# Gated per-token head attention followed by a top-2 mixture of experts

A Trainium2 kernel in Tile, and a series of changes to it. Each change is traced through the code, then its result is given.

The kernel takes 8,192 tokens in nine groups and, for each group, applies a layer norm, lets each of 16 heads attend to the context heads at or before it, and adds the gated result to `x`. It then routes each token to two of eight experts: rows are scattered to DRAM (`xs`), multiplied in pairs of 128-row blocks, scattered to `ys`, and added back by accumulating DMAs, beside a shared expert. Apart from the set-up of constants, every operation is first recorded by `Recorder.add`, which finds `deps` from per-buffer logs of keyed reads and writes, and puts each later user of a buffer `behind` the operation that opened it. `R.order` then plays the operations on five modelled engines, opening tiles of a tag in `turn` order unless the tag is in `ANYHOW`, and the code is emitted by modelled start time. `manual_schedule` keeps that order on PE, DVE, ACT and SP, manual dependencies order POOL, and the framework adds the semaphores.

## The inputs

The reference program's inputs, by name, type and shape:

~~~text
x: float32 [128, 64, 128]
ctx_1024: float32 [128, 64, 128]
g_xattn: float32 [1]
g_ffn: float32 [1]
L0_ffn_router_w: float32 [8, 128]
L0_ffn_experts_bias: float32 [8]
L0_ffn_w1: float32 [8, 128, 256]
L0_ffn_w3: float32 [8, 128, 256]
L0_ffn_w2: float32 [8, 256, 128]
L0_ffn_sw1: float32 [1, 128, 256]
L0_ffn_sw3: float32 [1, 128, 256]
L0_ffn_sw2: float32 [1, 256, 128]
~~~

## The kernel

This version passes the check below.

~~~python
import math
from contextlib import ExitStack
import concourse.bass as bass
import concourse.tile as tile
from concourse import mybir
from concourse.masks import make_identity
from concourse._compat import with_exitstack
FP = mybir.dt.float32
I32 = mybir.dt.int32
AF = mybir.ActivationFunctionType
ALU = mybir.AluOpType
AX = mybir.AxisListType
ENG = mybir.EngineType
PSUM = bass.MemoryType.PSUM
DRAM = bass.MemoryType.DRAM
SYNC = mybir.DependencyInfo(mybir.DependencyClass.Sync, mybir.DependencyReason.DATA)
ORDER = mybir.DependencyInfo(mybir.DependencyClass.NoSync, mybir.DependencyReason.DATA)
P = 128
D = 128
H = 256
HC = H // P
E = 8
K = 2
NH = 16
HD = D // NH
EPS = 1e-5
LOWEST = -3e38
STAGES = [[4, 8, 8, 8], [8, 8, 8], [8, 4]]
JS = [j for s in STAGES for j in s]
NG = len(JS)
JM = max(JS)
JH = 4
SQ = [8, 4, 2, 1]
PAIRS = {s: NH // (2 * s) * s * s for s in SQ}
OFF = {8: 0, 4: 64, 2: 96, 1: 112, 0: 120}
NS = 136
WW = 2 * H + HC * D
NOBODY = 1 << 16
XW = D + 2
PRW = 2048
PE, DVE, ACT, POOL, SP = "PE", "DVE", "ACT", "POOL", "SP"
class Buf:
    def __init__(self, pool, shape, dt, tag, name, bufs):
        self.args, self.tag, self.bufs, self.pool = (shape, dt, name), tag, bufs, pool
        self.tile, self.users, self.log, self.turn = None, [], [], 0
    def get(self):
        if self.tile is None:
            shape, dt, name = self.args
            self.tile = self.pool.tile(shape, dt, tag=self.tag, name=name, bufs=self.bufs)
        return self.tile
class View:
    def __init__(self, buf, path=(), key=None):
        self.buf, self.path, self.key = buf, path, key
    def _with(self, *step):
        return View(self.buf, self.path + (step,), self.key)
    def __getitem__(self, i):
        return self._with("__getitem__", i)
    def rearrange(self, *a, **k):
        return self._with("rearrange", *a, k)
    def unsqueeze(self, i):
        return self._with("unsqueeze", i)
    def to_broadcast(self, s):
        return self._with("to_broadcast", s)
    def bitcast(self, dt):
        return self._with("bitcast", dt)
    def part(self, key):
        return View(self.buf, self.path, key)
    def get(self):
        v = self.buf.get()
        for name, *a in self.path:
            k = a.pop() if a and isinstance(a[-1], dict) else {}
            v = getattr(v, name)(*a, **k)
        return v
def real(v):
    return v.get() if isinstance(v, View) else v
class Op:
    def __init__(self, eng, emit, us, lat, prio, table, size):
        self.eng, self.emit, self.us, self.lat = eng, emit, us, lat
        self.prio, self.table, self.size = prio, table, size
        self.deps, self.behind, self.next, self.new = set(), set(), [], []
        self.ins, self.start, self.end = [], None, None
class Recorder:
    def __init__(self):
        self.ops, self.prio = [], 0.0
    def at(self, prio):
        self.prio = prio
    def add(self, eng, emit, us, r=(), w=(), after=(), behind=(), lat=0.06, table=None, size=0):
        self.prio += 1e-5
        op = Op(eng, emit, us, lat, self.prio, table, size)
        op.deps.update(after)
        op.behind.update(behind)
        for views, writes in ((r, False), (w, True)):
            for v in views:
                if not isinstance(v, View):
                    continue
                log = v.buf.log
                if not v.buf.users:
                    op.new.append(v.buf)
                elif v.buf.users[0] is not op:
                    op.behind.add(v.buf.users[0])
                if not v.buf.users or v.buf.users[-1] is not op:
                    v.buf.users.append(op)
                for key, other, wrote in log:
                    if other is not op and (writes or wrote) and (
                        key is None or v.key is None or key == v.key
                    ):
                        op.deps.add(other)
                log.append((v.key, op, writes))
        self.ops.append(op)
        return op
    def order(self):
        for op in self.ops:
            op.behind -= op.deps
            for d in op.deps | op.behind:
                d.next.append(op)
        todo = {op: len(op.deps) + len(op.behind) for op in self.ops}
        slots = {}
        free = {e: 0.0 for e in (PE, DVE, ACT, POOL, SP)}
        wait = {e: [] for e in free}
        table, wire = None, 0.0
        ready = {op: 0.0 for op in self.ops}
        for op in self.ops:
            if not todo[op]:
                wait[op.eng].append(op)
        done = []
        def opens(op):
            t = 0.0
            for b in op.new:
                held = slots.setdefault(b.tag, [])
                if b.tag not in ANYHOW and b.turn != len(held):
                    return None
                if len(held) >= b.bufs:
                    users = held[-b.bufs].users
                    if any(u.end is None for u in users):
                        return None
                    t = max(t, max(u.end for u in users))
            return t
        while len(done) < len(self.ops):
            first = None
            cands = {}
            for e, ops in wait.items():
                for op in ops:
                    t = opens(op) if op.new else 0.0
                    if t is None:
                        continue
                    t = max(t, ready[op], free[e])
                    cands.setdefault(e, []).append((t, op))
                    if first is None or t < first[0]:
                        first = (t, e)
            assert first is not None, [
                (e, [(o.prio, [b.args[2] for b in o.new]) for o in ops[:4]]) for e, ops in wait.items()
            ]
            t0, e = first
            def rank(c):
                t, op = c
                switch = op.table is not None and table is not None and op.table != table
                return op.prio + (0.3 if switch else 0.0)
            t, op = min((c for c in cands[e] if c[0] <= t0 + LOOK.get(e, 0.0)), key=rank)
            wait[e].remove(op)
            us = op.us
            if op.table is not None:
                us += 1.3 if op.table != table else 0.0
                table = op.table
            op.start = t
            free[e] = t + us
            op.end = t + us + op.lat
            if op.size:
                wire = max(wire, t + us) + op.size / WIRE
                op.end = max(op.end, wire + 1.6)
            for b in op.new:
                slots[b.tag].append(b)
            for n in op.next:
                same = n.eng == op.eng and not op.size
                ready[n] = max(ready[n], t + us if same or op in n.behind else op.end)
                todo[n] -= 1
                if not todo[n]:
                    wait[n.eng].append(n)
            done.append(op)
        return sorted(done, key=lambda o: o.start)
WIRE = 290e3
ANYHOW = {"m", "gp", "up", "sg"}
LOOK = {}
@with_exitstack
def kernel_body(
    ctx: ExitStack,
    tc: tile.TileContext,
    x: bass.AP,
    ctx_in: bass.AP,
    g_xattn: bass.AP,
    g_ffn: bass.AP,
    router_w: bass.AP,
    experts_bias: bass.AP,
    w1: bass.AP,
    w3: bass.AP,
    w2: bass.AP,
    sw1: bass.AP,
    sw3: bass.AP,
    sw2: bass.AP,
    out: bass.AP,
):
    nc = tc.nc
    starts = [P * sum(JS[:g]) for g in range(NG)]
    xf = x.rearrange("b l d -> (b l) d")
    cf = ctx_in.rearrange("b l d -> (b l) d")
    of = out.rearrange("b l d -> (b l) d")
    def rows_of(t, g):
        return t[starts[g] : starts[g] + P * JS[g], :].rearrange("(p j) d -> p j d", p=P)
    const = ctx.enter_context(tc.tile_pool(name="const", bufs=1))
    dram = ctx.enter_context(tc.tile_pool(name="dram", bufs=1, space=DRAM))
    sb = ctx.enter_context(tc.tile_pool(name="sb", bufs=2))
    ps = ctx.enter_context(tc.tile_pool(name="ps", bufs=2, space=PSUM))
    R = Recorder()
    counts = {}
    def buf(tag, shape, dt=FP, bufs=2, pool=None):
        counts[tag] = counts.get(tag, 0) + 1
        b = Buf(pool or sb, shape, dt, tag, f"{tag}_{counts[tag] - 1}", bufs)
        b.turn = counts[tag] - 1
        return View(b)
    def psum(tag, shape, bufs):
        return buf(tag, shape, FP, bufs, ps)
    def record(eng, call, us, r, w, **kw):
        box = []
        def emit():
            got = call()
            box.extend(got if isinstance(got, list) else [got])
            return box
        op = R.add(eng, emit, us, r, w, **kw)
        op.ins = box
        return op
    def fixed(eng, handle, base, per):
        class Calls:
            def __getattr__(self, method):
                def call(out, *a, n=0, us=None, table=None, **k):
                    w = [out] + ([k["accum_out"]] if "accum_out" in k else [])
                    r = list(a) + [v for name, v in k.items() if name != "accum_out"]
                    return record(
                        eng,
                        lambda: getattr(handle, method)(
                            real(out), *[real(v) for v in a], **{q: real(v) for q, v in k.items()}
                        ),
                        us if us is not None else base + per * n,
                        r, w, table=table,
                    )
                return call
        return Calls()
    V = fixed(DVE, nc.vector, 0.16, 1.045e-3)
    A = fixed(ACT, nc.scalar, 0.15, 0.88e-3)
    G = fixed(POOL, nc.gpsimd, 0.15, 0.6e-3)
    def matmuls(jobs, us, also=()):
        def call():
            got = []
            for j in jobs:
                o, a, b = (real(v) for v in j[:3])
                if len(j) == 3:
                    got.append(nc.tensor.transpose(o, a, b))
                else:
                    got.append(nc.tensor.matmul(o, a, b, start=j[3], stop=j[4]))
            return got
        return record(
            PE, call, us, [v for j in jobs for v in j[1:3]],
            [j[0] for j in jobs] + list(also), lat=0.25,
        )
    guard = tc.manual_schedule(engines={ENG.PE, ENG.DVE, ENG.Activation, ENG.SP})
    ctx.enter_context(guard)
    xs_ = {g: buf(f"x{g}", [P, JS[g], D], bufs=1) for g in range(NG)}
    ct_ = {}
    def load(g):
        J = JS[g]
        ct_[g] = buf("ct", [P, JM, D], bufs=CT)[:, :J]
        for dst, src in ((xs_[g], xf), (ct_[g], cf)):
            record(
                SP, lambda dst=dst, src=src: nc.sync.dma_start(out=real(dst), in_=rows_of(src, g)),
                0.7, [], [dst], lat=2.0, size=P * J * D * 4, after=started[g - 2 : g - 1] if g > 1 else [],
            )
    started = []
    rw = const.tile([E, D], FP, name="rw")
    nc.scalar.dma_start(out=rw, in_=router_w)
    gx = const.tile([P, 1], FP, name="gx")
    nc.scalar.dma_start(out=gx, in_=g_xattn.partition_broadcast(P))
    gf = const.tile([P, 1], FP, name="gf")
    nc.scalar.dma_start(out=gf, in_=g_ffn.partition_broadcast(P))
    eb = const.tile([P, E], FP, name="eb")
    nc.scalar.dma_start(out=eb, in_=experts_bias.partition_broadcast(P))
    w1s = const.tile([P, H], FP, name="w1s")
    w3s = const.tile([P, H], FP, name="w3s")
    w2s = const.tile([P, HC, D], FP, name="w2s")
    ident = const.tile([P, P], FP, name="ident")
    make_identity(nc, ident)
    mhalf = const.tile([P, JM], FP, name="mhalf")
    nc.gpsimd.memset(mhalf, -0.5)
    ones = const.tile([P, P], FP, name="ones")
    nc.gpsimd.memset(ones, 1.0)
    before = const.tile([P, P], FP, name="before")
    nc.gpsimd.memset(before, 1.0)
    nc.gpsimd.affine_select(
        out=before, in_=before, pattern=[[1, P]], compare_op=ALU.is_gt, fill=0.0,
        base=0, channel_multiplier=-1,
    )
    rank = const.tile([P, E], FP, name="rank")
    for e in range(E):
        nc.gpsimd.memset(rank[:, e : e + 1], float(E - e))
    chain = {}
    for J in sorted(set(JS)):
        chain[J] = const.tile([P, E, K * J + 1], FP, name=f"chain{J}")
        nc.gpsimd.memset(chain[J], 1.0)
        nc.gpsimd.memset(chain[J][:, :, 0:1], 0.0)
    groups, stage_of = [], {}
    for s, js in enumerate(STAGES):
        groups.append(list(range(len(stage_of), len(stage_of) + len(js))))
        for g in groups[s]:
            stage_of[g] = s
    TOK = [P * sum(js) for js in STAGES]
    REG = [t + P for t in TOK]
    nblk = {}
    for s, gs in enumerate(groups):
        had, rows = 0, 0
        for g in gs:
            rows += K * P * JS[g]
            n = rows // P + (E - 1 if g == gs[-1] else 1 - E)
            n = n + n % 2 if g == gs[-1] else n - n % 2
            nblk[g] = max(n - had, 0)
            had += nblk[g]
    NBM = max(nblk.values())
    xs = [dram.tile([E * REG[s], XW], FP, name=f"xs{s}") for s in range(len(STAGES))]
    ys = [dram.tile([K * TOK[s], D], FP, name=f"ys{s}") for s in range(len(STAGES))]
    wall = dram.tile([E, P, WW], FP, name="wall")
    bidx_i = const.tile([P, NBM], I32, name="bidx_i")
    nc.gpsimd.iota(bidx_i, pattern=[[1, NBM]], base=0, channel_multiplier=0)
    pidx_i = const.tile([P, 1], I32, name="pidx_i")
    nc.gpsimd.iota(pidx_i, pattern=[[1, 1]], base=0, channel_multiplier=1)
    zr = const.tile([P, XW], FP, name="zr")
    nc.gpsimd.memset(zr, 0.0)
    nc.gpsimd.memset(zr[:, D + 1 :].bitcast(I32), NOBODY)
    tgx = const.tile([P, 1], FP, name="tgx")
    nc.scalar.activation(tgx, gx, AF.Tanh)
    tgf = const.tile([P, 1], FP, name="tgf")
    nc.scalar.activation(tgf, gf, AF.Tanh)
    htgf = const.tile([P, 1], FP, name="htgf")
    nhtgf = const.tile([P, 1], FP, name="nhtgf")
    rwT = const.tile([P, E], FP, name="rwT")
    bidx = const.tile([P, NBM], FP, name="bidx")
    pidx = const.tile([P, 1], FP, name="pidx")
    eidx = const.tile([P, E], FP, name="eidx")
    eoff, carry0 = {}, {}
    for reg in sorted(set(REG)):
        eoff[reg] = const.tile([P, E], FP, name=f"eoff{reg}")
        carry0[reg] = const.tile([P, E], FP, name=f"carry{reg}")
    def tables():
        got = [
            nc.vector.tensor_scalar(htgf, tgf, 0.5, None, ALU.mult),
            nc.vector.tensor_scalar(nhtgf, tgf, -0.5, None, ALU.mult),
            nc.vector.tensor_copy(bidx, bidx_i),
            nc.vector.tensor_copy(pidx, pidx_i),
            nc.vector.tensor_scalar(eidx, rank, -1.0, float(E), ALU.mult, ALU.add),
        ]
        for reg in eoff:
            got.append(
                nc.vector.tensor_scalar(eoff[reg], eidx, float(reg), float(P), ALU.mult, ALU.add)
            )
            got.append(
                nc.vector.tensor_scalar(
                    carry0[reg], eidx, float(reg // P), 1.0, ALU.mult, ALU.add
                )
            )
        return got
    R.at(-2.0)
    load(0)
    R.at(-1.9)
    load(1)
    R.at(-1.5)
    heads = {}
    for s in range(len(STAGES)):
        heads[s] = record(
            SP,
            lambda s=s: nc.sync.dma_start(
                out=xs[s].rearrange("(e r) w -> r e w", e=E)[:P],
                in_=zr.unsqueeze(1).to_broadcast([P, E, XW]),
            ),
            0.7, [], [], lat=3.0, size=P * E * XW * 4,
        )
    def fetch():
        got = [
            nc.sync.dma_start(out=w1s, in_=sw1[0]),
            nc.sync.dma_start(out=w3s, in_=sw3[0]),
            nc.sync.dma_start(out=w2s, in_=sw2[0].rearrange("(c p) d -> p c d", p=P)),
        ]
        got.append(nc.sync.dma_start(out=wall[:, :, 0:H], in_=w1))
        got.append(nc.sync.dma_start(out=wall[:, :, H : 2 * H], in_=w3))
        for c in range(HC):
            got.append(
                nc.sync.dma_start(
                    out=wall[:, :, 2 * H + c * D : 2 * H + (c + 1) * D],
                    in_=w2[:, c * P : (c + 1) * P, :],
                )
            )
        return got
    fetched = record(SP, fetch, 5.0, [], [], lat=5.0, size=7 * 512 * 1024)
    tabled = record(DVE, tables, 2.5, [], [])
    rwp = psum("m", [P, E], PM)
    matmuls([(rwp, rw, ident[:E, :E])], 0.3)
    rotated = V.tensor_copy(rwT, rwp, us=0.2)
    def stats(dst, src, g, which):
        J = JS[g]
        def t(name):
            return buf(f"{name}{which}", [P, JM])[:, :J]
        sm, nb, ss, rs, mb = t("sm"), t("nb"), t("ss"), t("rs"), t("mb")
        V.tensor_reduce(sm, src, AX.X, ALU.add, n=J * D)
        V.tensor_scalar(nb, sm, -1.0 / (D * math.sqrt(D)), None, ALU.mult, n=J)
        for j in range(J):
            A.activation(
                dst[:, j, :], src[:, j, :], AF.Square, bias=nb[:, j : j + 1],
                scale=1.0 / math.sqrt(D), accum_out=ss[:, j : j + 1], us=0.6,
            )
        G.tensor_scalar(rs, ss, EPS, None, ALU.add, us=0.3)
        G.tensor_tensor(rs, rs, mhalf[:, :J], ALU.pow, us=2.0)
        V.scalar_tensor_tensor(mb, sm, -1.0 / D, rs, ALU.mult, ALU.mult, n=J)
        return rs, mb
    def normed(dst, src, g, rs, mb):
        for j in range(JS[g]):
            A.activation(
                dst[:, j, :], src[:, j, :], AF.Identity,
                bias=mb[:, j : j + 1], scale=rs[:, j : j + 1], us=0.5,
            )
    q_ = {}
    def first_norm(g):
        q_[g] = buf("q", [P, JM, D])[:, : JS[g]]
        r = stats(q_[g], xs_[g], g, "a")
        normed(q_[g], xs_[g], g, *r)
    def halves(t, s):
        v = t.rearrange("p j (t w s d) -> p (j t) w s d", w=2, s=s, d=HD)
        return v[:, :, 1], v[:, :, 0]
    out_of = {}
    def attention(g):
        J = JS[g]
        first = len(R.ops)
        q, ct = q_.pop(g), ct_.pop(g)
        sc = buf("sc", [P, JM * NS])
        qc = {}
        for s in (8, 4, 2):
            qc[s] = buf(f"qc{s}", [P, JM * NH // 2, HD], bufs=1)[:, : J * NH // 2]
            A.copy(
                qc[s].rearrange("p (t s) d -> p t s d", s=s), halves(q, s)[0], n=J * D // 2
            )
        def level(t, s):
            n = PAIRS[s] if s else NH
            return t[:, OFF[s] * J : (OFF[s] + n) * J].part(s)
        def square(t, s):
            return level(t, s).rearrange("p (t q k) -> p t q k", q=s, k=s)
        def products():
            return buf("pr", [P, PRW], bufs=PR)
        def summed(dst, pr, n):
            pr = pr.rearrange("p (n d) -> p n d", d=HD)
            if g not in EARLY:
                V.tensor_reduce(dst, pr, AX.X, ALU.add, n=n * HD)
                return
            acc = psum("m", [P, n], PM)
            matmuls(
                [(acc, ident, pr[:, :, d], d == 0, d == HD - 1) for d in range(HD)],
                1.75e-3 * n * HD,
            )
            A.copy(dst, acc, n=n)
        for s in SQ:
            T = J * NH // (2 * s)
            n = T * s * s
            parts = max(1, n * HD // PRW)
            hi, lo = halves(q, s)[0], halves(ct, s)[1]
            for h in range(parts):
                t0, tn = h * T // parts, T // parts
                a0, an = h * n // parts, n // parts
                pr = products()[:, : an * HD]
                if s > 1:
                    V.tensor_tensor(
                        pr.rearrange("p (a k d) -> p a k d", k=s, d=HD),
                        qc[s][:, t0 * s : (t0 + tn) * s]
                        .unsqueeze(2).to_broadcast([P, tn * s, s, HD]),
                        lo[:, t0 : t0 + tn]
                        .rearrange("p t k d -> p t (k d)")
                        .unsqueeze(2)
                        .to_broadcast([P, tn, s, s * HD]),
                        ALU.mult, n=an * HD,
                    )
                else:
                    V.tensor_tensor(
                        pr.rearrange("p (t d) -> p t d", d=HD), hi[:, :, 0], lo[:, :, 0],
                        ALU.mult, n=an * HD,
                    )
                summed(level(sc, s)[:, a0 : a0 + an], pr, an)
        pr = products()[:, : J * D]
        V.tensor_tensor(
            pr, q.rearrange("p j d -> p (j d)"), ct.rearrange("p j d -> p (j d)"),
            ALU.mult, n=J * D,
        )
        summed(level(sc, 0), pr, J * NH)
        started.append(R.ops[first + 4])
        mx = buf("mx", [P, JM * NH])[:, : J * NH]
        A.copy(mx, level(sc, 0), n=J * NH)
        def late(t, s):
            return t.rearrange("p (t w s) -> p t w s", w=2, s=s)[:, :, 1]
        V.tensor_tensor(
            late(mx, 1), late(mx, 1), level(sc, 1).rearrange("p (t s) -> p t s", s=1), ALU.max,
            n=J * NH // 2,
        )
        for s in (2, 4, 8):
            m = buf(f"mt{s}", [P, JM * NH // 2])[:, : J * NH // 2]
            m = m.rearrange("p (t s) -> p t s", s=s)
            V.tensor_reduce(m, square(sc, s), AX.X, ALU.max, n=J * PAIRS[s])
            V.tensor_tensor(late(mx, s), late(mx, s), m, ALU.max, n=J * NH // 2)
        V.tensor_tensor(level(sc, 0), level(sc, 0), mx, ALU.subtract, n=J * NH)
        for s in (1, 2, 4, 8):
            T = J * NH // (2 * s)
            V.tensor_tensor(
                square(sc, s), square(sc, s),
                late(mx, s).unsqueeze(3).to_broadcast([P, T, s, s]), ALU.subtract,
                n=J * PAIRS[s],
            )
        cut = OFF[4] * J
        A.activation(
            sc[:, cut : NS * J], sc[:, cut : NS * J], AF.Exp, scale=1.0 / math.sqrt(HD),
            n=NS * J - cut, table="exp",
        )
        A.activation(
            sc[:, :cut].part(8), sc[:, :cut].part(8), AF.Exp, scale=1.0 / math.sqrt(HD),
            n=cut, table="exp",
        )
        o = psum("o", [P, JM, D], 1)[:, :J]
        def valued(s, a0, an, t0, tn):
            lo = ct.rearrange("p j (t d) -> p (j t) d", d=HD) if s == 0 else halves(ct, s)[1]
            pv = products()[:, : an * HD]
            wide = level(sc, s)[:, a0 : a0 + an].unsqueeze(2).to_broadcast([P, an, HD])
            if s == 0:
                V.tensor_tensor(
                    pv.rearrange("p (t d) -> p t d", d=HD), wide, lo, ALU.mult, n=an * HD
                )
            else:
                V.tensor_tensor(
                    pv.rearrange("p (a d) -> p a d", d=HD), wide,
                    lo[:, t0 : t0 + tn].rearrange("p t k d -> p t (k d)")
                    .unsqueeze(2).to_broadcast([P, tn, s, s * HD]),
                    ALU.mult, n=an * HD,
                )
            return pv
        pv = valued(0, 0, J * NH, 0, 0)
        matmuls(
            [
                (o[:, h : h + JH, :], ident, pv[:, h * D : (h + JH) * D], True, False)
                for h in range(0, J, JH)
            ],
            0.86 * J // JH,
        )
        sums = buf("sums", [P, JM * NH * 3 // 2])
        half = J * NH // 2
        part = {s: sums[:, i * half : (i + 1) * half].part(s) for i, s in enumerate((2, 4, 8))}
        for s in (2, 4, 8):
            V.tensor_reduce(
                part[s].rearrange("p (t s) -> p t s", s=s), square(sc, s), AX.X, ALU.add,
                n=J * PAIRS[s],
            )
        part[1] = level(sc, 1)
        den = psum("m", [P, JM * NH], PM)[:, : J * NH]
        matmuls(
            [(den, ident, level(sc, 0), True, False)]
            + [
                (late(den, s), ident, part[s].rearrange("p (t s) -> p t s", s=s), False, s == 8)
                for s in (1, 2, 4, 8)
            ],
            1.0,
        )
        rd = buf("rd", [P, JM * NH])[:, : J * NH]
        V.reciprocal(rd, den, us=0.1 + 6.7e-3 * J * NH)
        for s in (1, 2, 4, 8):
            T = J * NH // (2 * s)
            n = T * s * s
            parts = max(1, n * HD // PRW)
            for h in range(parts):
                t0, tn = h * T // parts, T // parts
                a0, an = h * n // parts, n // parts
                pv = valued(s, a0, an, t0, tn)
                pv = pv.rearrange("p (a k d) -> p a k d", k=s, d=HD)
                j0, jn = h * J // parts, J // parts
                for i in range(0, jn, JH):
                    m = min(JH, jn)
                    matmuls(
                        [
                            (
                                o[:, j0 + i : j0 + i + m, :].rearrange(
                                    "p j (t w q d) -> p (j t) w q d", w=2, q=s, d=HD
                                )[:, :, 1],
                                ident,
                                pv[:, i * NH // 2 : (i + m) * NH // 2, k, :].rearrange(
                                    "p (t q) d -> p t q d", q=s
                                ),
                                False,
                                s == 8 and k == s - 1,
                            )
                            for k in range(s)
                        ],
                        0.112 * m * s,
                    )
        out_of[g] = (o, rd)
    last_sums = {}
    puts_by, puts, results = {}, {s: [heads[s]] for s in range(len(STAGES))}, {}
    for s in range(len(STAGES)):
        results[s] = []
    def rest(g, t):
        s = stage_of[g]
        J = JS[g]
        KJ = K * J
        xg = xs_[g]
        o, rd = out_of.pop(g)
        R.at(t - 0.3)
        on = buf("pr", [P, PRW], bufs=PR)[:, : J * D].rearrange("p (j d) -> p j d", d=D)
        V.scalar_tensor_tensor(
            on.rearrange("p j (h d) -> p (j h) d", d=HD),
            o.rearrange("p j (h d) -> p (j h) d", d=HD),
            tgx,
            rd.unsqueeze(2).to_broadcast([P, J * NH, HD]),
            ALU.mult,
            ALU.mult, n=J * D,
        )
        V.tensor_tensor(xg, xg, on, ALU.add, n=J * D)
        xm = buf("xm", [P, K, JM, XW])[:, :, :J]
        for k in range(K):
            ids = xm[:, k, :, D + 1].bitcast(I32).part(("id", k))
            record(
                POOL,
                lambda ids=ids, k=k: nc.gpsimd.iota(
                    real(ids), pattern=[[1, J]],
                    base=k * TOK[s] + starts[g] - starts[groups[s][0]], channel_multiplier=J,
                ),
                0.17, [], [ids],
            )
        xn = xm[:, 0, :, :D].part("x0")
        r = stats(xn, xg, g, "b")
        normed(xn, xg, g, *r)
        xT = buf("xT", [P, JM, P])[:, :J]
        for h in range(0, J, JH):
            tp = psum("m", [P, JH, P], PM)
            matmuls([(tp[:, j, :], xn[:, h + j, :], ident) for j in range(JH)], 0.5)
            A.copy(xT[:, h : h + JH].part(h), tp, n=JH * P)
        A.copy(xm[:, 1, :, :D].part("x1"), xn, n=J * D)
        lp = psum("m", [P, JM, E], PM)[:, :J]
        matmuls([(lp[:, j, :], xT[:, j, :], rwT, True, True) for j in range(J)], 0.23 * J)
        def r8(name):
            return buf(name, [P, JM, E])[:, :J]
        def r1(name):
            return buf(name, [P, JM])[:, :J]
        def wide(t):
            return t.unsqueeze(2).to_broadcast([P, J, E])
        rank_b = rank.unsqueeze(1).to_broadcast([P, J, E])
        lg = r8("lg")
        V.tensor_tensor(lg, lp, eb.unsqueeze(1).to_broadcast([P, J, E]), ALU.add, n=J * E)
        mm = buf("mm", [P, E * (K * JM + 1)])
        mm = mm[:, : E * (KJ + 1)].rearrange("p (e i) -> p e i", e=E)
        hot = mm[:, :, 1:]
        def best(src, k):
            m, eq, rk = r1(f"m{k}"), r8(f"eq{k}"), r1(f"r{k}")
            sel = hot[:, :, k * J : (k + 1) * J].rearrange("p e j -> p j e")
            V.tensor_reduce(m, src, AX.X, ALU.max, n=J * E)
            V.tensor_tensor(eq, src, wide(m), ALU.is_equal, n=J * E)
            V.tensor_tensor(eq, eq, rank_b, ALU.mult, n=J * E)
            V.tensor_reduce(rk, eq, AX.X, ALU.max, n=J * E)
            V.tensor_tensor(sel, wide(rk), rank_b, ALU.is_equal, n=J * E)
            return m, sel
        m1, sel1 = best(lg, 0)
        lg2 = r8("lg2")
        V.scalar_tensor_tensor(lg2, sel1, LOWEST, lg, ALU.mult, ALU.add, n=J * E)
        m2, sel2 = best(lg2, 1)
        df, th = r1("df"), r1("th")
        V.tensor_tensor(df, m1, m2, ALU.subtract, n=J)
        A.activation(th, df, AF.Tanh, scale=0.5, n=J, table="silu")
        V.tensor_scalar(
            xm[:, 0, :, D].part("w0"), th, htgf, htgf, ALU.mult, ALU.add, us=0.29
        )
        V.tensor_scalar(
            xm[:, 1, :, D].part("w1"), th, nhtgf, htgf, ALU.mult, ALU.add, us=0.29
        )
        cs = buf("cs", [P, E * (K * JM + 1)])
        cs = cs[:, : E * (KJ + 1)].rearrange("p (e i) -> p e i", e=E)
        before_it = carry0[REG[s]] if g == groups[s][0] else last_sums[g - 1]
        V.tensor_copy(mm[:, :, 0], before_it, n=E)
        V.tensor_tensor_scan(
            cs.rearrange("p e i -> p (e i)"),
            chain[J].rearrange("p e i -> p (e i)"),
            mm.rearrange("p e i -> p (e i)"),
            0.0,
            ALU.mult,
            ALU.add, us=0.45,
        )
        last_sums[g] = cs[:, :, KJ]
        pos = psum("m", [P, E * K * JM], PM)[:, : E * KJ]
        pos = pos.rearrange("p (e i) -> p e i", e=E)
        matmuls(
            [(pos, before, hot, True, False), (pos, ones, cs[:, :, 0:KJ], False, True)], 0.5
        )
        at = buf("at", [P, K * JM, E])[:, :KJ]
        V.tensor_tensor(
            at, pos.rearrange("p e i -> p i e"), hot.rearrange("p e i -> p i e"), ALU.mult,
            us=0.36,
        )
        slot = buf("slot", [P, K * JM], I32)[:, :KJ]
        def whole(at=at, slot=slot):
            with nc.allow_low_precision(reason="whole numbers"):
                return nc.vector.tensor_reduce(real(slot), real(at), AX.X, ALU.add)
        record(DVE, whole, 0.29, [at], [slot])
        for k in range(K):
            for j in range(J):
                i = k * J + j
                def put(k=k, j=j, i=i):
                    ins = nc.gpsimd.indirect_dma_start(
                        out=xs[s][:, :],
                        out_offset=bass.IndirectOffsetOnAxis(ap=real(slot[:, i : i + 1]), axis=0),
                        in_=real(xm[:, k, j, :]),
                        in_offset=None,
                    )
                    tc.declare_no_dep(ins.ins, group=f"put{s}", reason="disjoint rows")
                    tc.declare_no_dep(ins.ins, group=f"get{s}", reason="disjoint rows")
                    tc.add_to_no_dep_group(f"put{s}", ins.ins)
                    return ins
                puts[s].append(
                    record(
                        POOL, put, 1.27,
                        [
                            slot, xm[:, k, j, :D].part(f"x{k}"), xm[:, k, j, D].part(f"w{k}"),
                            xm[:, k, j, D + 1].part(("id", k)),
                        ],
                        [], lat=2.4, size=P * XW * 4,
                    )
                )
        puts_by[g] = list(puts[s])
        R.at(t + SHARED)
        for h0 in range(0, J, JH):
            rhs = xT[:, h0 : h0 + JH].rearrange("p j t -> p (j t)").part(h0)
            h = buf("hs", [P, HC, JH * P])
            for c in range(HC):
                gp, up = psum("gp", [P, JH * P], 2), psum("up", [P, JH * P], 2)
                matmuls([(gp, w1s[:, c * P : (c + 1) * P], rhs, True, True)], 0.86, [up])
                matmuls([(up, w3s[:, c * P : (c + 1) * P], rhs, True, True)], 0.86)
                sg = buf("sg", [P, JH * P], bufs=3)
                A.activation(sg, gp, AF.Silu, n=JH * P, table="silu")
                V.tensor_tensor(h[:, c, :].part(c), sg, up, ALU.mult, n=JH * P)
            op = psum("m", [P, JH, D], PM)
            matmuls(
                [
                    (
                        op[:, j, :], h[:, c, j * P : (j + 1) * P], w2s[:, c, :],
                        c == 0, c == HC - 1,
                    )
                    for j in range(JH)
                    for c in range(HC)
                ],
                1.8,
            )
            base = xg[:, h0 : h0 + JH]
            V.scalar_tensor_tensor(base, op, tgf, base, ALU.mult, ALU.add, us=0.75)
    done = {}
    def plan(g):
        s, n = stage_of[g], nblk[g]
        first, last = s not in done, g == groups[s][-1]
        eo = eoff[REG[s]]
        def t8(name, w=E, dt=FP):
            return buf(name, [P, w], dt)
        ends = psum("m", [P, E], PM)
        matmuls([(ends, ones, last_sums[g], True, True)], 0.25)
        ni = t8("ni", dt=I32)
        if last:
            V.scalar_tensor_tensor(ni, ends, float(P - 1), eo, ALU.add, ALU.subtract, n=E)
        else:
            V.tensor_tensor(ni, ends, eo, ALU.subtract, n=E)
        V.tensor_scalar(ni, ni, 7, None, ALU.arith_shift_right, n=E)
        nf = t8("nf")
        V.tensor_copy(nf, ni, n=E)
        if not first:
            V.tensor_tensor(nf, nf, done[s], ALU.subtract, n=E)
        cum = t8("cum", E + 1)
        V.memset(cum[:, 0:1], 0.0, n=1)
        V.tensor_tensor_scan(cum[:, 1:], ones[:, :E], nf, 0.0, ALU.mult, ALU.add, n=E)
        v = t8("v")
        V.scalar_tensor_tensor(v, cum[:, :E], -float(P), eo, ALU.mult, ALU.add, n=E)
        if not first:
            V.scalar_tensor_tensor(v, done[s], float(P), v, ALU.mult, ALU.add, n=E)
        dv = t8("dv", E - 1)
        V.tensor_tensor(dv, v[:, 1:], v[:, : E - 1], ALU.subtract, n=E)
        bb = bidx[:, :n]
        ge = buf("ge", [P, NBM, E - 1])[:, :n]
        V.tensor_tensor(
            ge,
            bb.unsqueeze(2).to_broadcast([P, n, E - 1]),
            cum[:, 1:E].unsqueeze(1).to_broadcast([P, n, E - 1]),
            ALU.is_ge, n=n * E,
        )
        tab = buf("tab", [P, NBM, 2], I32)
        def count(tab=tab, ge=ge):
            with nc.allow_low_precision(reason="whole numbers"):
                return nc.vector.tensor_reduce(real(tab[:, :n, 1]), real(ge), AX.X, ALU.add)
        record(DVE, count, 0.16 + n * 7e-3, [ge], [tab.part(1)])
        def pick(name, deltas, t0):
            w = buf("wk", [P, NBM, E - 1])[:, :n]
            V.tensor_tensor(
                w, ge, deltas.unsqueeze(1).to_broadcast([P, n, E - 1]), ALU.mult, n=n * E
            )
            r = t8(name, NBM)[:, :n]
            V.tensor_reduce(r, w, AX.X, ALU.add, n=n * E)
            V.tensor_scalar(r, r, t0, None, ALU.add, us=0.3)
            return r
        bs = pick("bs", dv, v[:, 0:1])
        if last:
            V.scalar_tensor_tensor(bs, bb, float(P), bs, ALU.mult, ALU.add, n=n)
            de, e0 = t8("de", E - 1), t8("e0", E)
            V.tensor_scalar(e0, ends, -float(P), None, ALU.add, n=E)
            V.tensor_tensor(de, e0[:, 1:], e0[:, : E - 1], ALU.subtract, n=E)
            be = pick("be", de, e0[:, 0:1])
            V.tensor_tensor(tab[:, :n, 0].part(0), bs, be, ALU.min, n=n)
            V.tensor_tensor(bs, bs, be, ALU.subtract, n=n)
            off = buf("off", [P, NBM], I32)
            V.tensor_scalar(bs, bs, pidx, float(NOBODY), ALU.is_gt, ALU.mult, us=0.36)
            V.tensor_copy(off[:, :n], bs, n=n)
            return tab, off
        V.scalar_tensor_tensor(tab[:, :n, 0].part(0), bb, float(P), bs, ALU.mult, ALU.add, n=n)
        ran = t8("ran", E + 1)
        V.tensor_scalar(ran, cum, float(n), None, ALU.min, n=E)
        now = t8("now")
        V.tensor_tensor(now, ran[:, 1:], ran[:, :E], ALU.subtract, n=E)
        if not first:
            V.tensor_tensor(now, now, done[s], ALU.add, n=E)
        done[s] = now
        return tab, None
    def block_pair(g, tab, off, b):
        s = stage_of[g]
        xb = buf("xb", [P, 2, XW], bufs=XB)
        wb = buf("wb", [P, 2, WW], bufs=XB)
        mine = list(puts_by[g])
        regs = []
        def peek():
            ins, values = nc.values_load_multi_w_load_instructions(
                real(tab[0:1, b : b + 2].rearrange("p b t -> p (b t)")), engines=(ENG.SP,),
                min_val=0, max_val=E * REG[s] - P,
                skip_runtime_bounds_check_because=WHY, bass_reorder=False,
            )
            for v, most in zip(values, [E * REG[s] - P, E - 1] * 2):
                regs.append(nc.s_assert_within(v, 0, most, skip_runtime_bounds_check_because=WHY))
            return list(ins)
        for i in range(2):
            def get(i=i):
                ins = [] if i else peek()
                got = nc.sync.dma_start(
                    out=real(xb[:, i, :]), in_=xs[s][bass.ds(regs[2 * i], P), :]
                )
                names = [p.ins[0].ins for p in mine]
                tc.declare_no_dep(
                    got.ins, group=f"put{s}", keep=names, reason="rows of later groups"
                )
                for put in names:
                    tc.add_manual_dep(got.ins, put.name, SYNC, reason="dispatched rows")
                tc.add_to_no_dep_group(f"get{s}", got.ins)
                return [got] + ins
            def weights(i=i):
                return nc.sync.dma_start(
                    out=real(wb[:, i, :]),
                    in_=wall[bass.ds(regs[2 * i + 1], 1), :, :].rearrange("o p w -> (o p) w"),
                )
            got = record(
                SP, get, 0.5 if i else 1.0, [tab], [xb.part(i)], after=mine, lat=2.0,
                size=P * XW * 4,
            )
            if not i:
                peeked = got
            record(
                SP, weights, 0.5, [], [wb.part(i)], after=[fetched], behind=[peeked], lat=2.0,
                size=P * WW * 4,
            )
        ids = [xb[:, i, D + 1 : D + 2].bitcast(I32).part(i) for i in range(2)]
        if off is not None:
            seen = buf("seen", [P, 2], I32, bufs=4)
            V.tensor_tensor(
                seen, xb[:, :, D + 1].bitcast(I32), off[:, b : b + 2], ALU.add, n=2
            )
            ids = [seen[:, i : i + 1] for i in range(2)]
        tp = psum("m", [P, 2, P], PM)
        xbT = buf("xbT", [P, 2, P], bufs=3)
        for i in range(2):
            matmuls([(tp[:, i, :].part(i), xb[:, i, :D].part(i), ident)], 0.12, [xbT])
        A.copy(xbT, tp, n=2 * P)
        gp = psum("gp", [P, 2, HC, P], 2)
        up = psum("up", [P, 2, HC, P], 2)
        for o, at in ((gp, 0), (up, H)):
            matmuls(
                [
                    (
                        o[:, i, c, :], wb[:, i, at + c * P : at + (c + 1) * P].part(i),
                        xbT[:, i, :], True, True,
                    )
                    for i in range(2)
                    for c in range(HC)
                ],
                0.9, [up] if o is gp else [],
            )
        sg = buf("sg", [P, 2, HC, P], bufs=3)
        A.activation(sg, gp, AF.Silu, n=2 * H, table="silu")
        h = buf("hb", [P, 2, HC, P], bufs=3)
        V.tensor_tensor(h, sg, up, ALU.mult, n=2 * H)
        op = psum("m", [P, 2, D], PM)
        matmuls(
            [
                (
                    op[:, i, :], h[:, i, c, :],
                    wb[:, i, 2 * H + c * D : 2 * H + (c + 1) * D].part(i),
                    c == 0, c == HC - 1,
                )
                for i in range(2)
                for c in range(HC)
            ],
            0.9,
        )
        yb = buf("yb", [P, 2, D], bufs=4)
        for i in range(2):
            A.activation(
                yb[:, i, :].part(i), op[:, i, :], AF.Copy, scale=xb[:, i, D : D + 1].part(i),
                us=0.37,
            )
            def put(i=i):
                ins = nc.gpsimd.indirect_dma_start(
                    out=ys[s][:, :],
                    out_offset=bass.IndirectOffsetOnAxis(ap=real(ids[i]), axis=0),
                    in_=real(yb[:, i, :]),
                    in_offset=None,
                    bounds_check=K * TOK[s] - 1,
                    oob_is_err=False,
                )
                tc.declare_no_dep(ins.ins, group=f"res{s}", reason="disjoint rows")
                tc.add_to_no_dep_group(f"res{s}", ins.ins)
                return ins
            results[s].append(
                record(POOL, put, 1.27, [yb.part(i), ids[i]], [], lat=2.4, size=P * D * 4)
            )
    def finish(g):
        s = stage_of[g]
        lo = starts[g] - starts[groups[s][0]]
        size = P * JS[g] * D * 4
        for k in range(K):
            def add(k=k):
                got = ys[s][k * TOK[s] + lo : k * TOK[s] + lo + P * JS[g], :]
                ins = nc.gpsimd.dma_start(
                    out=real(xs_[g].rearrange("p j d -> p (j d)")),
                    in_=got.rearrange("(p j) d -> p (j d)", p=P),
                    accum_op=ALU.add,
                )
                for put in results[s]:
                    tc.add_manual_dep(ins.ins, put.ins[0].ins.name, SYNC, reason="results")
                return ins
            record(
                POOL, add, 1.3, [xs_[g]], [xs_[g]], after=list(results[s]), lat=3.0, size=2 * size
            )
        record(
            SP, lambda: nc.sync.dma_start(out=rows_of(of, g), in_=real(xs_[g])),
            0.7, [xs_[g]], [], lat=2.0, size=size,
        )
    when = [sum(JS[:g]) / JM for g in range(NG + 1)]
    for g in range(NG):
        if g > 1:
            R.at(when[g] - 1.3)
            load(g)
        R.at(when[g] - 0.7)
        first_norm(g)
        R.at(when[g])
        attention(g)
        rest(g, when[g + 1])
        s = stage_of[g]
        if nblk[g]:
            R.at(when[g + 1] - 0.2)
            tab, off = plan(g)
            for b in range(0, nblk[g], 2):
                R.at(when[g + 1] + BLOCKS + b / nblk[g])
                block_pair(g, tab, off, b)
        if g == groups[s][-1]:
            for g2 in groups[s]:
                R.at(when[g + 1] + 1.5)
                finish(g2)
    order = R.order()
    prev, run = None, []
    for op in order:
        got = op.emit()
        if op.eng != POOL:
            continue
        for ins in got:
            ins = ins.ins
            if op.size:
                if prev is not None:
                    tc.add_manual_dep(ins, prev.name, ORDER, reason="order")
                run.append(ins)
            else:
                for b in run or ([prev] if prev is not None else []):
                    tc.add_manual_dep(ins, b.name, ORDER, reason="order")
                prev, run = ins, []
EARLY = (0, 1)
WHY = "the table holds places of blocks"
CT, PR, PM, XB = 2, 5, 2, 4
SHARED, BLOCKS = 0.3, 0.1
_INS = [
    "x", "ctx_1024", "g_xattn", "g_ffn", "L0_ffn_router_w", "L0_ffn_experts_bias",
    "L0_ffn_w1", "L0_ffn_w3", "L0_ffn_w2", "L0_ffn_sw1", "L0_ffn_sw3", "L0_ffn_sw2",
]
_OUTS = [((128, 64, 128), "float32")]
def kernel(**inputs):
    import numpy as _np
    import concourse.bacc as _bacc
    import concourse.tile as _tile
    from concourse import mybir as _mybir
    from concourse.bass_utils import run_bass_kernel_spmd as _run
    nc = _bacc.Bacc("TRN2", target_bir_lowering=False, num_devices=1)
    arrays, args = {}, []
    for name in _INS:
        a = _np.ascontiguousarray(inputs[name])
        arrays[f"in_{name}_dram"] = a
        args.append(
            nc.dram_tensor(
                f"in_{name}_dram", a.shape, _mybir.dt.from_np(a.dtype), kind="ExternalInput"
            ).ap()
        )
    for i, (shape, dtype) in enumerate(_OUTS):
        dt = _mybir.dt.from_np(_np.dtype(dtype))
        args.append(nc.dram_tensor(f"out_{i}_dram", shape, dt, kind="ExternalOutput").ap())
    with _tile.TileContext(nc) as tc:
        kernel_body(tc, *args)
    r = _run(nc, [arrays], core_ids=[0])
    got = tuple(r.results[0][f"out_{i}_dram"] for i in range(len(_OUTS)))
    return got[0]
~~~

## The check

Each version is built for the chip and then run in the instruction-level simulator with its race detector on. The run must end, and the outputs must be finite and agree with the reference within bounds. A version can fail by a data race (a PSUM bank conflict among them), a semaphore race, a deadlock, NaN or inf, wrong values, a read of memory that it has not written, or a refusal by the build. The simulator fills memory that was never written with NaN and refuses most reads of bytes that still belong to an earlier tile. Tile gives a tile its slot at its first write; tiles of one tag take their slots in the order in which the code first writes them, while other ready work may be reordered; a deadlock over slots is found when the kernel is built.

## Change 1, to the kernel above

~~~diff
--- before.py
+++ after.py
@@ -448,17 +448,6 @@
             return level(t, s).rearrange("p (t q k) -> p t q k", q=s, k=s)
         def products():
             return buf("pr", [P, PRW], bufs=PR)
-        def summed(dst, pr, n):
-            pr = pr.rearrange("p (n d) -> p n d", d=HD)
-            if g not in EARLY:
-                V.tensor_reduce(dst, pr, AX.X, ALU.add, n=n * HD)
-                return
-            acc = psum("m", [P, n], PM)
-            matmuls(
-                [(acc, ident, pr[:, :, d], d == 0, d == HD - 1) for d in range(HD)],
-                1.75e-3 * n * HD,
-            )
-            A.copy(dst, acc, n=n)
         for s in SQ:
             T = J * NH // (2 * s)
             n = T * s * s
@@ -484,13 +473,18 @@
                         pr.rearrange("p (t d) -> p t d", d=HD), hi[:, :, 0], lo[:, :, 0],
                         ALU.mult, n=an * HD,
                     )
-                summed(level(sc, s)[:, a0 : a0 + an], pr, an)
+                V.tensor_reduce(
+                    level(sc, s)[:, a0 : a0 + an], pr.rearrange("p (n d) -> p n d", d=HD),
+                    AX.X, ALU.add, n=an * HD,
+                )
         pr = products()[:, : J * D]
         V.tensor_tensor(
             pr, q.rearrange("p j d -> p (j d)"), ct.rearrange("p j d -> p (j d)"),
             ALU.mult, n=J * D,
         )
-        summed(level(sc, 0), pr, J * NH)
+        V.tensor_reduce(
+            level(sc, 0), pr.rearrange("p (n d) -> p n d", d=HD), AX.X, ALU.add, n=J * D
+        )
         started.append(R.ops[first + 4])
         mx = buf("mx", [P, JM * NH])[:, : J * NH]
         A.copy(mx, level(sc, 0), n=J * NH)
@@ -991,7 +985,6 @@
                 for b in run or ([prev] if prev is not None else []):
                     tc.add_manual_dep(ins, b.name, ORDER, reason="order")
                 prev, run = ins, []
-EARLY = (0, 1)
 WHY = "the table holds places of blocks"
 CT, PR, PM, XB = 2, 5, 2, 4
 SHARED, BLOCKS = 0.3, 0.1
~~~

The change deletes `summed` and `EARLY`, so every group sums its score products with `V.tensor_reduce` straight into `sc` instead of using identity matmuls into `m` for two groups. Two things are to be checked: whether `R.ops[first + 4]`, kept in `started`, is still an operation that `load` may wait on, and whether each reduce covers exactly its slice of `level(sc, s)` before `mx` and `Exp` read it.

In `attention`, `first = len(R.ops)` is followed by three `A.copy` calls into `qc8`, `qc4` and `qc2`, then the `s = 8` product, then its reduce. `R.ops[first + 4]` is therefore a `V.tensor_reduce` in every group. `load(g)` takes `started[g - 2 : g - 1]` when `started` holds g entries, so it waits for the reduce of group g - 2. Everything that reduce needs was recorded before `load(g)`, so the wait closes no circle.

With J = 8 and s = 8, n is 512 and `n * HD` is 4,096, which gives two parts of an = 256, each from 2,048 `pr` columns. Every other case has one part. Since n equals `PAIRS[s] * J`, the parts fill a level from `OFF[s] * J` to the next offset, and level 0 gets J * 16 columns from J * 120.

Each reduce writes under key s. The `mx` copy reads key 0, the second `Exp` key 8, and the first `Exp` has no key, which matches all. `add` thus puts every reduce in its reader's `deps`, and `order` emits it first.

Verdict: it passes the check.

Result: the version passed the check.

## Change 2, to the kernel above

~~~diff
--- before.py
+++ after.py
@@ -501,7 +501,7 @@
             n=J * NH // 2,
         )
         for s in (2, 4, 8):
-            m = buf(f"mt{s}", [P, JM * NH // 2])[:, : J * NH // 2]
+            m = buf("mt", [P, JM * NH // 2])[:, : J * NH // 2]
             m = m.rearrange("p (t s) -> p t s", s=s)
             V.tensor_reduce(m, square(sc, s), AX.X, ALU.max, n=J * PAIRS[s])
             V.tensor_tensor(late(mx, s), late(mx, s), m, ALU.max, n=J * NH // 2)
@@ -608,7 +608,7 @@
         xg = xs_[g]
         o, rd = out_of.pop(g)
         R.at(t - 0.3)
-        on = buf("pr", [P, PRW], bufs=PR)[:, : J * D].rearrange("p (j d) -> p j d", d=D)
+        on = buf("on", [P, JM, D], bufs=1)[:, :J]
         V.scalar_tensor_tensor(
             on.rearrange("p j (h d) -> p (j h) d", d=HD),
             o.rearrange("p j (h d) -> p (j h) d", d=HD),
~~~

The change gives the three `mt{s}` buffers one tag, `mt`, with two slots, and moves `on` from the `pr` tag to a one-slot tag of its own. Two things are to be checked: whether all pools still fit in SBUF with the added `on` slot, and whether every `mt` and `on` tile's readers can finish before the next tile of its tag needs the slot.

Pool `sb` reserves `bufs` slots per tag, padded to 32 bytes. Per partition the nine `x` tags take 32,768 bytes, `pr` 40,960, `wb` 24,576, `xm` 16,640, the four tags `ct`, `q`, `xT` and `hs` 32,768, `sc` 8,704, the `qc` tags with `sg` and `hb` 18,432, and `xb`, `yb` and `xbT` 11,392. The small tags take 17,216, of which the three `mt` tags are 1,536.

The change cuts those to 2 × 256 = 512 and adds 8 × 128 × 4 = 4,096 for `on`, so `sb` goes from 203,456 to 206,528 bytes. Pool `const` holds another 7,360, which makes 213,888. The Trainium skill's page "SBUF — State Buffer" gives 224 KiB less 16 KiB of DMA scratch, about 208 KiB or 212,992 bytes. The pools exceed it.

Each `mt` tile is written by a `V.tensor_reduce` and read by the next `V.tensor_tensor`; `on` is written and then read by `V.tensor_tensor(xg, xg, on, ALU.add, n=J * D)`. All run on DVE and need no later tile, so the slots drain, but the build cannot place the pool.

Verdict: the build refuses it.

Result: the version was refused by the build.

~~~text
ValueError: Not enough space for pool "sb" with 201.6875 kb per partition, max_allocated=0 in MemoryType.SB. There was 200.65625 kb per partition left
  Pool allocated at kernel.py:210
  line 1023, in kernel: kernel_body(tc, *args)
~~~

## Change 3, to the kernel above

~~~diff
--- before.py
+++ after.py
@@ -120,7 +120,7 @@
         table, wire = None, 0.0
         ready = {op: 0.0 for op in self.ops}
         for op in self.ops:
-            if not todo[op]:
+            if not op.deps:
                 wait[op.eng].append(op)
         done = []
         def opens(op):
@@ -171,7 +171,7 @@
                 slots[b.tag].append(b)
             for n in op.next:
                 same = n.eng == op.eng and not op.size
-                ready[n] = max(ready[n], t + us if same or op in n.behind else op.end)
+                ready[n] = max(ready[n], t + us if same else op.end)
                 todo[n] -= 1
                 if not todo[n]:
                     wait[n.eng].append(n)
~~~

The change seeds `wait` with operations whose `deps` are empty, whatever their `behind` holds, and makes a `behind` successor on another engine ready at `op.end`. Two things are to be checked: whether each operation enters `wait` exactly once and only after everything in its `behind`, and whether the second `iota` into `xm` is emitted after the operation that opens that `xm` slot.

A group's second `iota` writes `xm` under key `("id", 1)`, so its `deps` are empty, its `behind` holds the first `iota`, and its `todo` is 1. The new test puts it in `wait` at once; when the first `iota` runs, `todo` reaches 0 and it is appended again. A `k = 1` put starts with `todo` 5: `whole`, the `x1` copy, the `w1` scalar, and both iotas. The second `iota` runs twice and lowers it twice, so the put is released with one of the first three outstanding.

When the DVE fills the wait for `th` and `pos` with a later group's 2.3 us product, both can be ready when it ends. Then `w0` and `w1` go before `at` and `whole` by priority. The put is ready 0.35 us after `w1` starts; `whole` starts 0.65 us after it. With POOL idle, the put is emitted first and takes its offsets from `slot` columns nobody has written.

For groups 2 to 8 `order` also plays the second `iota` while `opens` holds the first back, but its second play overwrites `op.start`, so both emissions follow the first `iota`. `done` counts each second `iota` twice, so the loop stops with nine operations unplayed at the end; the `slot` read is met before their absence.

Verdict: it reads memory that it has not written, or goes out of bounds.

Result: the version read memory that it had not written, or went out of bounds.

~~~text
RuntimeError: Attempt to read data for sbuf tensor slot_1_824 (id: 175) accessed memory that's uninitialized
~~~

## Change 4, to the kernel above

~~~diff
--- before.py
+++ after.py
@@ -484,7 +484,10 @@
                         pr.rearrange("p (t d) -> p t d", d=HD), hi[:, :, 0], lo[:, :, 0],
                         ALU.mult, n=an * HD,
                     )
-                summed(level(sc, s)[:, a0 : a0 + an], pr, an)
+                V.tensor_reduce(
+                    level(sc, s)[:, a0 : a0 + an], pr.rearrange("p (n d) -> p n d", d=HD),
+                    AX.X, ALU.add, n=an * HD,
+                )
         pr = products()[:, : J * D]
         V.tensor_tensor(
             pr, q.rearrange("p j d -> p (j d)"), ct.rearrange("p j d -> p (j d)"),
~~~

The change sums the products of every level in `SQ` with `V.tensor_reduce`, leaving `summed` and its `EARLY` branch for level 0 alone. Two things are to be checked: whether each reduce fills its `a0` to `a0 + an` slice of `level(sc, s)` from the `pr` tile just written, and whether `R.ops[first + 4]` remains an operation whose completion `load` may wait on without a cycle.

Each pass of the part loop calls `products()` anew, `V.tensor_tensor` fills `[:, : an * HD]` of it, and the reduce reads that same view, so the log puts the product in the reduce's `deps`. For J = 8 and s = 8, n is 512: two parts, a0 = 0 and 256, each from 2,048 columns. Every other case has one part. Since n equals `PAIRS[s] * J`, the slices tile the level exactly, under key s. Level 0 of groups 0 and 1 still sums eight identity matmuls, `start` at d = 0 and `stop` at d = 7, in at most 128 fp32 columns, and `A.copy(dst, acc, n=n)` writes key 0, the key that the `mx` copy reads.

After `first` come three `qc` copies, the first product and its reduce, so `R.ops[first + 4]` is now a DVE reduce in every group. `load(g)` waits for the one of group g - 2, recorded in that group's `attention`. Its inputs are older still, and the `ct` slot that `load(g)` opens waits for group g - 2's users and for group g - 1's `ct` to be opened. Every edge points to an earlier record, so no cycle forms.

Verdict: it passes the check.

Result: the version passed the check.
